# A change to a kernel

A Trainium2 kernel in raw Bass. Each change is traced through the code before it is run; then its result is given, and at the end why.

## The inputs

The reference program's inputs, by name, type and shape:

~~~text
x: float32 [64, 64, 128]
ctx_1024: float32 [64, 64, 128]
g_xattn: float32 [1]
g_ffn: float32 [1]
L0_ffn_shared_w1: float32 [512, 128]
L0_ffn_shared_w2: float32 [128, 512]
L0_ffn_experts_w1: float32 [8, 512, 128]
L0_ffn_experts_w2: float32 [8, 128, 512]
L0_ffn_gate_w: float32 [8, 128]
~~~

## The kernel

This version passes the check below. Parts that the changes do not touch are left out, as marked.

~~~python
import concourse.bass as bass
from concourse import mybir
from contextlib import ExitStack
def flamingo_gated_moe(nc, xP, ctxT, g_both, sw1T, sw2T, w1T, w2T, gateT, outP):
    f32 = mybir.dt.float32
    bf16 = mybir.dt.bfloat16
    i32 = mybir.dt.int32
    u32 = mybir.dt.uint32
    ALU = mybir.AluOpType
    ACT = mybir.ActivationFunctionType
    AX = mybir.AxisListType.X
    ds = bass.ds
    P = 128
    S = 64
    D = 128
    T = xP.shape[1]
    H = sw1T.shape[1]
    E = w1T.shape[1] // H
    STRIP = gateT.shape[1]
    K = 2
    TILES = T // P
    HC = H // P
    G = 4
    GROUPS = TILES // G
    GW = G * D
    GS = G * S
    EPS = 1e-5
    PARTS = 2
    GB = 4
    GC = 6
    STAGES = 3
    STAGE_TILES = (K * GB * G, (GROUPS - GB) * G, (GROUPS - GB) * G)
    FIRST_TILES = STAGE_TILES[0] + STAGE_TILES[1]
    KINDS = 4
    SEGMENTS = KINDS * E
    USED = (K * T + E * (P - 1)) // P
    def whole_pairs(tiles):
        return -(-(tiles * P - E * (2 * P - 1)) // (2 * P))
    PAIRS = whole_pairs(FIRST_TILES)
    FULL = 2 * PAIRS
    EARLY = 2 * whole_pairs(STAGE_TILES[0])
    FIRST_DONE = FIRST_TILES + E - 1
    GC_DONE = FIRST_DONE + (GC - GB) * G
    SPARE = USED - K * TILES
    P_SHIFT = P.bit_length() - 1
    PADS = E + SPARE
    REGION = T + P
    RANKED = 8
    ID, TOP, AT = D, D + 1, D + 1 + RANKED
    ROW = AT + RANKED
    X_RING = 12
    W_RING = 8
    Y_RING = 12
    H_SLOTS = 6
    SET = 4
    X_SETS = 3
    T_AHEAD = 6
    COMBINE_AT = FIRST_DONE + 3
    POWERS2 = 4
    LAST = GROUPS - 1
    LATE = LAST - 1
    sets = [range(max(0, a), min(USED, a + SET)) for a in range(FULL % SET - SET, USED, SET)]
    SETS = len(sets)
    set_of = {b: s for s, blocks in enumerate(sets) for b in blocks}
    set_from = {blocks[0]: s for s, blocks in enumerate(sets)}
    WEIGHTS = PAIRS + USED - FULL
    def weights_of(b):
        return b // 2 if b < FULL else b - PAIRS
    def first_of(i):
        return 2 * i if i < PAIRS else i + PAIRS
    def last_with(b):
        return b | 1 if b < FULL else b
    UP_BANKS, Y_BANKS = ((1, 2), (1, 2, 5, 6)), ((3, 7), (3, 7, 4))
    def bank_of(b, banks):
        return banks[0][b % len(banks[0])] if b < EARLY else banks[1][(b - EARLY) % len(banks[1])]
    def earlier(b, banks):
        return max((a for a in range(b) if bank_of(a, banks) == bank_of(b, banks)), default=-1)
    def up_ahead(b):
        return 2 if b < EARLY else 3
    LOADS = ((0, 1), (1, 2), (2, 4), (4, 6), (6, 8))
    load_of = [next(i for i, (a, b) in enumerate(LOADS) if a <= g < b) for g in range(GROUPS)]
    stack = ExitStack()
    with stack:
        def sb(name, shape, dt=f32):
            return stack.enter_context(nc.sbuf_tensor(name, shape, dt))
        def sem(name):
            return stack.enter_context(nc.semaphore(name))
        x_dram = nc.dram_tensor("expert_rows", ((E + 1) * REGION, ROW), f32, kind="Internal").ap()
        y_dram = nc.dram_tensor("y_rows", (K * T + PADS * P, D), f32, kind="Internal").ap()
        y_by_token = [y_dram[k * T:(k + 1) * T, :].rearrange("(p c) d -> p (c d)", p=P) for k in range(K)]
        xres = sb("xres", [P, T])
        kT = sb("kT", [D, T])
        nT = sb("nT", [D, T])
        n = sb("n", [P, TILES, ROW])
        pad = sb("pad", [P, PADS, ROW])
        sw1 = sb("sw1", [D, H])
        sw2 = sb("sw2", [P, HC * D])
        w2 = sb("w2", [P, E * HC * D])
        w1_ring = sb("w1_ring", [D, W_RING, H])
        gT = sb("gT", [D, STRIP])
        strips = sb("strips", [P, P])
        ident = sb("ident", [P, P])
        mask = sb("mask", [P, S])
        ident_b = sb("ident_b", [P, P], bf16)
        ident_s = sb("ident_s", [P, G, S], bf16)
        before = sb("before", [P, P], bf16)
        not_before = sb("not_before", [P, P], bf16)
        ones = sb("ones", [P, P], bf16)
        expert_row = sb("expert_row", [P, E], u32)
        region_row = sb("region_row", [P, SEGMENTS - E])
        region_share = sb("region_share", [P, PARTS, E, G], bf16)
        block_start = sb("block_start", [P, USED])
        expert_step = sb("expert_step", [P, SEGMENTS])
        ones_s = sb("ones_s", [P, SEGMENTS])
        tanh_g = sb("tanh_g", [P, 2])
        stats = sb("stats", [P, 2, 2, G, 6])
        mv = sb("mv", [P, GROUPS + 3, 2, G, 2])
        var_eps = sb("var_eps", [P, GROUPS + 3, 2, G])
        rstd = sb("rstd", [P, GROUPS + 3, 2, G])
        shift = sb("shift", [P, GROUPS + 3, 2, G])
        neg_mean = sb("neg_mean", [P, GROUPS + 3, 2, G])
        half_bits = sb("half_bits", [P, 2, 2, G], i32)
        square = sb("square", [P, 2, 2, G])
        minus_half = sb("minus_half", [P, G])
        warm = sb("warm", [P, 512], bf16)
        unused = sb("unused", [P, 2])
        q = sb("q", [P, 2, GW])
        scores = sb("scores", [P, 2, GS])
        sT = sb("sT", [P, 2, HC, GW])
        pick = sb("pick", [P, GROUPS, G, K, E])
        tally = sb("tally", [P, G + PARTS * E * (G + 1)], bf16)
        so_far = tally[:, 0:PARTS * E * (G + 1)].rearrange("p (e t) -> p e t", t=G + 1)
        to_add = tally[:, G:].rearrange("p (e t) -> p e t", t=G + 1)
        restart = sb("restart", [P, PARTS * E, G + 1], bf16)
        placed = sb("placed", [P, G, K, E])
        slot = sb("slot", [P, TILES, K], i32)
        second_at = sb("second_at", [P, (GROUPS - GB) * G])
        offset_at = sb("offset_at", [P, (GROUPS - GB) * G, E])
        offset = sb("offset", [P, (GROUPS - GB) * G])
        count = sb("count", [P, PARTS * E])
        count_gc = sb("count_gc", [P, E])
        count_early = sb("count_early", [P, E])
        capped = sb("capped", [P, 1 + E])
        taken = sb("taken", [P, E])
        base = sb("base", [P, 1])
        until = sb("until", [P, SEGMENTS - E])
        rows_i = sb("rows_i", [P, SEGMENTS], i32)
        rows = sb("rows", [P, SEGMENTS])
        length = sb("length", [P, SEGMENTS])
        starts = sb("starts", [P, SEGMENTS + 1])
        upto = sb("upto", [P, SEGMENTS])
        gain = sb("gain", [P, SEGMENTS])
        end_row = sb("end_row", [1, E], i32)
        passed = sb("passed", [P, (USED - FULL) * SEGMENTS])
        steps = sb("steps", [P, (USED - FULL) * SEGMENTS])
        gained = sb("gained", [1, (USED - FULL) * SEGMENTS])
        expert_of = sb("expert_of", [P, USED])
        row_f = sb("row_f", [1, USED])
        row_at = sb("row_at", [1, USED], i32)
        weight_at = sb("weight_at", [1, USED], i32)
        is_second = sb("is_second", [P, USED])
        gap = sb("gap", [P, USED])
        side = sb("side", [P, USED])
        margin = sb("margin", [P, USED])
        half_g = sb("half_g", [P, 1])
        tanh_gap = sb("tanh_gap", [P, USED])
        gate = sb("gate", [P, USED])
        dest = sb("dest", [P, USED], i32)
        x_ring = sb("x_ring", [P, X_RING, ROW])
        xT = sb("xT", [D, X_SETS, SET * P])
        hT = sb("hT", [P, H_SLOTS, H])
        y = sb("y", [P, Y_RING, D])
        bank = [stack.enter_context(nc.psum_tensor(f"bank{i}", [P, 512], f32)) for i in range(8)]
        ps_q, ps_n = bank[1], bank[2]
        ps_first_q, ps_first_n = [bank[1], bank[6]], [bank[2], bank[3]]
        ps_s = [bank[0], bank[4], bank[7], bank[5], bank[0], bank[7], bank[0], bank[7]]
        COPIED = (4, 5)
        ps_warm = bank[3]
        ps_logit, ps_pos = bank[3][:, 3 * P:3 * P + G * STRIP], bank[3][:, G * E:(1 + PARTS) * G * E]
        ps_strips = bank[2][:, 0:P]
        ps_gc = bank[3][:, (1 + PARTS) * G * E:(1 + PARTS) * G * E + E]
        ps_early = bank[3][:, (1 + PARTS) * G * E + E:(1 + PARTS) * G * E + 2 * E]
        ps_so, ps_sup = [bank[4], bank[7]] * (LATE // 2) + [bank[0]], [bank[5], bank[6]]
        ps_last_sup, ps_last_so = [bank[1], bank[2], bank[5], bank[6]], [bank[1], bank[2]]
        ps_x = bank[0]
        shared = kT
        second_rows = [nT[:, g * GW:(g + 1) * GW] for g in range(LAST)] + [q[:, 0]]
        consts_ready = sem("consts_ready")
        pool_steps = sem("pool_steps")
        cleared = sem("cleared")
        g_in = sem("g_in")
        gT_in = sem("gT_in")
        x_in = [sem(f"x_in{i}") for i in range(len(LOADS))]
        ctx_in = [sem(f"ctx_in{i}") for i in range(len(LOADS))]
        sw_in = sem("sw_in")
        sw2_in = sem("sw2_in")
        w2_in = sem("w2_in")
        tanh_done = sem("tanh_done")
        s_psum = sem("s_psum")
        scores_done = sem("scores_done")
        scores_copied = sem("scores_copied")
        warm_ready = sem("warm_ready")
        stats1_part = sem("stats1_part")
        stats1_done = sem("stats1_done")
        shift1_done = sem("shift1_done")
        q_done = sem("q_done")
        attn_psum = sem("attn_psum")
        x1_done = sem("x1_done")
        stats2_part = sem("stats2_part")
        stats2_done = sem("stats2_done")
        rstd2_done = sem("rstd2_done")
        shift2_done = sem("shift2_done")
        pairs_done = sem("pairs_done")
        n_done = sem("n_done")
        nT_psum = sem("nT_psum")
        nT_done = sem("nT_done")
        strips_psum = sem("strips_psum")
        strips_done = sem("strips_done")
        logit_psum = sem("logit_psum")
        route = sem("route")
        top_done = sem("top_done")
        top_at_done = sem("top_at_done")
        so_far_done = sem("so_far_done")
        pos_psum = sem("pos_psum")
        pos_read = sem("pos_read")
        slots_done = sem("slots_done")
        x_scattered = [sem(f"x_scattered{h}") for h in range(STAGES)]
        count_psum = sem("count_psum")
        count_read = sem("count_read")
        end_row_done = sem("end_row_done")
        tables_done = sem("tables_done")
        padded_out = sem("padded_out")
        gap_done = sem("gap_done")
        gate_done = sem("gate_done")
        sup_psum = sem("sup_psum")
        sT_done = sem("sT_done")
        sdown_done = sem("sdown_done")
        shared_out = sem("shared_out")
        shared_done = sem("shared_done")
        x_loaded = [sem(f"x_loaded{j}") for j in range(X_RING)]
        scattered = [sem(f"scattered{j}") for j in range(Y_RING)]
        w1_in = [sem(f"w1_in{j}") for j in range(W_RING)]
        xT_psum = sem("xT_psum")
        xT_done = sem("xT_done")
        up_psum = sem("up_psum")
        hT_done = sem("hT_done")
        y_psum = sem("y_psum")
        y_done = sem("y_done")
        y_loaded = [[sem(f"y_loaded{k}_{g}") for g in range(GROUPS)] for k in range(K)]
        last_y_loaded = [sem(f"last_y_loaded{half}") for half in range(2)]
        late_summed = sem("late_summed")
        last_added = sem("last_added")
        half_done = sem("half_done")
        out_done = sem("out_done")
        stored = sem("stored")
        def at_least(eng, semaphore, value):
            if value > 0:
                eng.wait_ge(semaphore, value)
        def last_of(s):
            return sets[s][-1] + 1
        def stage_of(g, k):
            return 0 if g < GB else 1 + k
        def ps_up(b):
            return bank[bank_of(b, UP_BANKS)]
        def ps_y(b):
            return bank[bank_of(b, Y_BANKS)][:, 0:D]
        def group(g):
            return slice(g * GW, (g + 1) * GW)
        def tile(g, t):
            return slice(g * GW + t * D, g * GW + (t + 1) * D)
        def half_cols(half):
            return slice(half * GW // 2, (half + 1) * GW // 2)
        def last_cols(half):
            return slice(LAST * GW + half * GW // 2, LAST * GW + (half + 1) * GW // 2)
        def steps_to(g):
            return g + 2
        def tiles_of(half):
            return range(half * G // 2, (half + 1) * G // 2)
        def norms_of(half):
            return slice(half * G // 2, (half + 1) * G // 2)
        def masked(g):
            return scores[:, g] if g < 2 else hT[:, g - 2, 0:GS]
        def scored_in_bank_of(g):
            return max((a for a in range(g) if ps_s[a] is ps_s[g]), default=None)
        def first(g):
            return g, 1
        def second(g):
            return g + 2, 0
# ... lines 289 to 291 left out
            def load_tokens(i):
                a, b = LOADS[i]
                sp.dma_start(xres[:, a * GW:b * GW], xP[:, a * GW:b * GW]).then_inc(x_in[i], 16)
            def load_context(i):
                a, b = LOADS[i]
                sp.dma_start(kT[:, a * GW:b * GW], ctxT[:, a * GW:b * GW]).then_inc(ctx_in[i], 16)
# ... lines 298 to 316 left out
            def fill_end(e):
                sp.reg_load(end_reg[e % 2], end_row[0:1, e:e + 1])
                at = sp.snap(end_reg[e % 2], min_val=e * REGION, max_val=e * REGION + T)
                sp.dma_start(x_dram[ds(at, P), :], pad[:, e, :]).then_inc(padded_out, 16)
# ... lines 321 to 329 left out
            def load_x(s):
                at_least(sp, xT_psum, s - X_SETS + 1)
                at_least(sp, gap_done, s - X_SETS + 1)
                for i, b in enumerate(sets[s]):
                    j = s % X_SETS * SET + i
                    sp.reg_load(row_reg[i % 2], row_at[0:1, b:b + 1])
                    at = sp.snap(row_reg[i % 2], min_val=0, max_val=E * REGION + (SPARE - 1) * P)
                    sp.dma_start(x_ring[:, j], x_dram[ds(at, P), :]).then_inc(x_loaded[j], 16)
            def y_complete(until):
                for j in range(Y_RING):
                    sp.wait_ge(scattered[j], 16 * len(range(j, until, Y_RING)))
            def load_y(k, g):
                sp.dma_start(second_rows[g] if k else kT[:, group(g)], y_by_token[k][:, group(g)]).then_inc(y_loaded[k][g], 16)
            def store(g):
                sp.wait_ge(out_done, g + 1)
                sp.dma_start(outP[:, group(g)], xres[:, group(g)]).then_inc(stored, 16)
# ... lines 346 to 396 left out
            def chained(instruction):
                step[0] += 1
                instruction.then_inc(pool_steps, 1)
                pool.wait_ge(pool_steps, step[0])
# ... lines 401 to 417 left out
            def norm(slot_kind, some, done):
                slot, kind = slot_kind
                chained(pool.tensor_tensor(rstd[:, slot, kind, some], var_eps[:, slot, kind, some], minus_half[:, some], ALU.pow))
                pool.tensor_tensor(shift[:, slot, kind, some], neg_mean[:, slot, kind, some], rstd[:, slot, kind, some],
                                   ALU.mult).then_inc(done, 1)
            def norm1_half(half):
                pool.wait_ge(stats1_done, half + 1)
                norm(first(0), norms_of(half), shift1_done)
            def norm2_half(half):
                pool.wait_ge(stats2_done, half + 1)
                norm(second(0), norms_of(half), shift2_done)
            def norm1(g):
                pool.wait_ge(stats1_done, steps_to(g))
                norm(first(g), slice(0, G), shift1_done)
            def norm2(g):
                pool.wait_ge(stats2_done, steps_to(g))
                norm(second(g), slice(0, G), shift2_done)
# ... lines 435 to 451 left out
            def block_constants():
                chained(pool.iota(block_start[:, :], pattern=[[P, USED]], base=0, channel_multiplier=0,
                                  allow_small_or_imprecise_dtypes=True))
                pool.wait_ge(cleared, 1)
                chained(pool.iota(pad[:, :, ID], pattern=[[P, PADS]], base=K * T, channel_multiplier=1,
                                  allow_small_or_imprecise_dtypes=True))
                pool.memset(unused[:, 0:1], 0.0).then_inc(consts_ready, 1)
            def scatter_x(g, t, k):
                i = g * G + t
                pool.indirect_dma_start(out=x_dram[:, :],
                                        out_offset=bass.IndirectOffsetOnAxis(ap=slot[:, i, k:k + 1], axis=0),
                                        in_=n[:, i, :], in_offset=None).then_inc(x_scattered[stage_of(g, k)], 16)
# ... lines 464 to 483 left out
            def scatter_y(b):
                j = b % Y_RING
                pool.wait_ge(y_done, b + 1)
                pool.indirect_dma_start(out=y_dram[:, :],
                                        out_offset=bass.IndirectOffsetOnAxis(ap=dest[:, b:b + 1], axis=0),
                                        in_=y[:, j], in_offset=None).then_inc(scattered[j], 16)
# ... lines 490 to 497 left out
        def _(act):
# ... lines 499 to 527 left out
            def copy_scores(g):
                act.wait_ge(s_psum, g + 1)
                act.activation(masked(g), ps_s[g][:, 0:GS], ACT.Copy).then_inc(scores_copied, 1)
            def evacuate_first_nT(half):
                act.wait_ge(nT_psum, half + 1)
                act.activation(nT[:, half_cols(half)], ps_first_n[half][:, half_cols(half)], ACT.Copy).then_inc(nT_done, 1)
            def evacuate_nT(g):
                act.wait_ge(nT_psum, steps_to(g))
                act.activation(nT[:, group(g)], ps_n[:, :], ACT.Copy).then_inc(nT_done, 1)
            def evacuate_strips(g):
                act.wait_ge(strips_psum, g + 1)
                at_least(act, logit_psum, g)
                act.activation(strips[:, :], ps_strips, ACT.Copy).then_inc(strips_done, 1)
            def shared_silu(i):
                g = i // HC
                act.wait_ge(sup_psum, i + 1)
                at_least(act, sdown_done, g - 1)
                act.activation(sT[:, g % 2, i % HC], ps_sup[i % 2][:, :], ACT.Silu).then_inc(sT_done, 1)
            def copy_shared(g):
                act.wait_ge(sdown_done, g + 1)
                act.activation(shared[:, group(g)], ps_so[g][:, :], ACT.Copy, scale=tanh_g[:, 1:2]).then_inc(shared_out, 1)
            def tanh_gates():
                act.wait_ge(g_in, 16)
                act.activation(tanh_g[:, :], tanh_g[:, :], ACT.Tanh).then_inc(tanh_done, 1)
                act.wait_ge(tanh_done, 1)
                act.activation(half_g[:, :], tanh_g[:, 1:2], ACT.Copy, scale=0.5).then_inc(tanh_done, 1)
                act.wait_ge(tanh_done, 2)
# ... lines 555 to 640 left out
            def set_gates(s):
                act.wait_ge(gap_done, s + 1)
                cols = slice(sets[s][0], last_of(s))
                act.activation(tanh_gap[:, cols], gap[:, cols], ACT.Tanh, scale=0.5).then_inc(gate_done, 1)
                act.wait_ge(gate_done, 2 * s + 1)
                act.activation(gate[:, cols], tanh_gap[:, cols], ACT.Identity, bias=half_g[:, :], scale=half_g[:, :])\
                    .then_inc(gate_done, 1)
            def silu(b):
                act.wait_ge(up_psum, b + 1)
                at_least(act, y_psum, last_with(b - H_SLOTS) + 1 if b >= H_SLOTS else 0)
                act.activation(hT[:, b % H_SLOTS], ps_up(b)[:, :], ACT.Silu).then_inc(hT_done, 1)
            def evacuate_y(b):
                act.wait_ge(y_psum, b + 1)
                at_least(act, scattered[b % Y_RING], 16 * (b // Y_RING))
                act.wait_ge(gate_done, 2 * (set_of[b] + 1))
                act.activation(y[:, b % Y_RING], ps_y(b), ACT.Copy, scale=gate[:, b:b + 1]).then_inc(y_done, 1)
# ... lines 657 to 674 left out
        def _(dve):
            step = [0]
            def chained(instruction):
                step[0] += 1
                instruction.then_inc(route, 1)
                dve.wait_ge(route, step[0])
            def mean_variance(g, slot_kind, which, part_done):
                slot, kind = slot_kind
                for t in range(G):
                    dve.bn_stats(stats[:, which, g % 2, t, :], xres[:, tile(g, t)]).then_inc(part_done, 1)
                dve.wait_ge(part_done, G * (2 * g + 1))
                for t in range(G):
                    dve.bn_aggr(mv[:, slot, kind, t, :], stats[:, which, g % 2, t, :]).then_inc(part_done, 1)
                dve.wait_ge(part_done, G * (2 * g + 2))
            def half_mean_variance(half, slot_kind, which, part_done):
                slot, kind = slot_kind
                for t in tiles_of(half):
                    dve.bn_stats(stats[:, which, 0, t, :], xres[:, tile(0, t)]).then_inc(part_done, 1)
                dve.wait_ge(part_done, G * half + G // 2)
                for t in tiles_of(half):
                    dve.bn_aggr(mv[:, slot, kind, t, :], stats[:, which, 0, t, :]).then_inc(part_done, 1)
                dve.wait_ge(part_done, G * (half + 1))
            def for_power(slot_kind, some=slice(0, G)):
                slot, kind = slot_kind
                dve.tensor_scalar(neg_mean[:, slot, kind, some], mv[:, slot, kind, some, 0], -1.0, None, ALU.mult)
                return dve.tensor_scalar(var_eps[:, slot, kind, some], mv[:, slot, kind, some, 1], EPS, None, ALU.add)
            def half_statistics1(half):
                dve.wait_ge(x_in[load_of[0]], 16)
                half_mean_variance(half, first(0), 0, stats1_part)
                for_power(first(0), norms_of(half)).then_inc(stats1_done, 1)
            def half_residual(half):
                dve.wait_ge(tanh_done, 1)
                dve.wait_ge(attn_psum, half + 1)
                dve.scalar_tensor_tensor(out=xres[:, half_cols(half)], in0=ps_first_q[half][:, half_cols(half)], scalar=tanh_g[:, 0:1],
                                         in1=xres[:, half_cols(half)], op0=ALU.mult, op1=ALU.add).then_inc(x1_done, 1)
            def half_statistics2(half):
                dve.wait_ge(x1_done, half + 1)
                half_mean_variance(half, second(0), 1, stats2_part)
                for_power(second(0), norms_of(half)).then_inc(stats2_done, 1)
            def statistics1(g):
                dve.wait_ge(x_in[load_of[g]], 16)
                mean_variance(g, first(g), 0, stats1_part)
                if g < GROUPS // 2:
                    for_power(first(g)).then_inc(stats1_done, 1)
            def norms(slots, kinds):
# ... lines 720 to 728 left out
                return dve.scalar_tensor_tensor(out=shift[:, slots, kinds], in0=mv[:, slots, kinds, :, 0], scalar=-1.0,
                                                in1=out, op0=ALU.mult, op1=ALU.mult)
            def mask_scores(g):
                if g == 0:
                    dve.wait_ge(consts_ready, 1)
                if g in COPIED:
                    dve.wait_ge(scores_copied, COPIED.index(g) + 1)
                else:
                    dve.wait_ge(s_psum, g + 1)
                from_ = masked(g) if g in COPIED else ps_s[g][:, 0:GS]
                dve.tensor_tensor(masked(g).rearrange("p (t d) -> p t d", d=S), from_.rearrange("p (t d) -> p t d", d=S),
                                  mask[:, :].unsqueeze(1).to_broadcast([P, G, S]), ALU.mult).then_inc(scores_done, 1)
            def residual(g):
                dve.wait_ge(attn_psum, steps_to(g))
                dve.scalar_tensor_tensor(out=xres[:, group(g)], in0=ps_q[:, :], scalar=tanh_g[:, 0:1],
                                         in1=xres[:, group(g)], op0=ALU.mult, op1=ALU.add).then_inc(x1_done, 1)
            def statistics2(g):
                dve.wait_ge(x1_done, steps_to(g))
                mean_variance(g, second(g), 1, stats2_part)
                if g < POWERS2:
                    for_power(second(g)).then_inc(stats2_done, 1)
            def add_shared(g):
                dve.wait_ge(shared_out, g + 1)
                dve.tensor_tensor(xres[:, group(g)], xres[:, group(g)], shared[:, group(g)], ALU.add).then_inc(shared_done, 1)
            def choose(g):
                tiles = slice(g * G, (g + 1) * G)
                if g == 0:
                    dve.wait_ge(consts_ready, 2)
                dve.wait_ge(logit_psum, g + 1)
                for i in range(g * G, (g + 1) * G):
                    dve.max(out=n[:, i, TOP:TOP + RANKED], in_=ps_logit[:, i % G * STRIP:i % G * STRIP + E]).then_inc(top_done, 1)
                dve.wait_ge(top_done, G * (g + 1))
                for i in range(g * G, (g + 1) * G):
                    dve.max_index(out=n[:, i, AT:AT + RANKED].bitcast(u32), in_max=n[:, i, TOP:TOP + RANKED],
                                  in_values=ps_logit[:, i % G * STRIP:i % G * STRIP + E]).then_inc(top_at_done, 1)
                dve.wait_ge(top_at_done, G * (g + 1))
                chained(dve.tensor_tensor(pick[:, g],
                                          n[:, tiles, AT:AT + K].bitcast(u32).unsqueeze(3).to_broadcast([P, G, K, E]),
                                          expert_row[:, :].unsqueeze(1).unsqueeze(1).to_broadcast([P, G, K, E]),
                                          ALU.is_equal))
                apart = E if g < GB else PARTS * E
                if g < GB:
                    chained(dve.tensor_tensor(to_add[:, 0:E, 1:].rearrange("p e t -> p t e"), pick[:, g, :, 0], pick[:, g, :, 1],
                                              ALU.add))
                else:
                    chained(dve.tensor_copy(to_add[:, :, 1:].rearrange("p e t -> p t e"),
                                            pick[:, g].rearrange("p t k e -> p t (k e)")))
                dve.tensor_tensor_scan(so_far[:, 0:apart].rearrange("p e t -> p (e t)"),
                                       restart[:, 0:apart].rearrange("p e t -> p (e t)"),
                                       to_add[:, 0:apart].rearrange("p e t -> p (e t)"), 0.0, ALU.mult, ALU.add)\
                    .then_inc(so_far_done, 1)
            def place(g):
                tiles = slice(g * G, (g + 1) * G)
                apart = E if g < GB else PARTS * E
                dve.wait_ge(pos_psum, g + 1)
                if g == GC - 1:
                    chained(dve.tensor_copy(count_gc[:, :], ps_gc))
                if g == GB - 1:
                    chained(dve.tensor_copy(count_early[:, :], ps_early))
                at = ps_pos[:, 0:apart * G].rearrange("p (e t) -> p t e", t=G)
                if g < GB:
                    dve.tensor_tensor(placed[:, :, :, :], pick[:, g], at.unsqueeze(2).to_broadcast([P, G, K, E]), ALU.mult)\
                        .then_inc(pos_read, 1)
                else:
                    dve.tensor_tensor(placed[:, :, :, :].rearrange("p t k e -> p t (k e)"),
                                      pick[:, g].rearrange("p t k e -> p t (k e)"), at, ALU.mult).then_inc(pos_read, 1)
                dve.wait_ge(pos_read, g + 1)
                if g < GB:
                    dve.tensor_reduce(slot[:, tiles, :], placed[:, :, :, :], AX, ALU.max).then_inc(slots_done, 1)
                else:
                    dve.tensor_reduce(slot[:, tiles, 0], placed[:, :, 0, :], AX, ALU.max).then_inc(slots_done, 1)
                    chained(dve.tensor_reduce(second_at[:, (g - GB) * G:(g - GB + 1) * G], placed[:, :, 1, :], AX, ALU.max))
            def count_rows():
                dve.wait_ge(count_psum, 1)
                dve.tensor_copy(count[:, :], ps_pos[:, 0:PARTS * E]).then_inc(count_read, 1)
                dve.wait_ge(count_read, 1)
            def place_second():
                chained(dve.tensor_tensor(offset_at[:, :, :], pick[:, GB:, :, 1, :].rearrange("p g t e -> p (g t) e"),
                                          count[:, 0:E].unsqueeze(1).to_broadcast([P, (GROUPS - GB) * G, E]), ALU.mult))
                chained(dve.tensor_reduce(offset[:, :], offset_at[:, :, :], AX, ALU.add))
                dve.tensor_tensor(slot[:, GB * G:, 1], second_at[:, :], offset[:, :], ALU.add).then_inc(slots_done, 1)
            def whole_blocks(segments, shift):
                chained(dve.tensor_scalar(rows_i[:, segments], rows_i[:, segments], shift, shift, ALU.logical_shift_right,
                                          ALU.logical_shift_left))
                chained(dve.tensor_copy(rows[:, segments], rows_i[:, segments]))
            def look_up(lo, hi, segments, moved):
                used = hi - lo
                cells = used * segments
                as_table = lambda t: t[:, 0:cells].rearrange("p (b s) -> p b s", s=segments)
                chained(dve.tensor_tensor(as_table(passed), upto[:, 0:segments].unsqueeze(1).to_broadcast([P, used, segments]),
                                          block_start[:, lo:hi].unsqueeze(2).to_broadcast([P, used, segments]), ALU.is_le))
                chained(dve.tensor_tensor(as_table(steps), as_table(passed),
                                          expert_step[:, 0:segments].unsqueeze(1).to_broadcast([P, used, segments]), ALU.mult))
                chained(dve.tensor_reduce(expert_of[:, lo:hi], as_table(steps), AX, ALU.add))
                chained(dve.tensor_tensor(as_table(gained), as_table(passed)[0:1],
                                          gain[0:1, 0:segments].unsqueeze(1).to_broadcast([1, used, segments]), ALU.mult))
                chained(dve.tensor_reduce(row_f[:, lo:hi], as_table(gained), AX, ALU.add))
                if moved is None:
                    chained(dve.tensor_tensor(row_at[:, lo:hi], row_f[:, lo:hi], block_start[0:1, lo:hi], ALU.add))
                else:
                    chained(dve.scalar_tensor_tensor(out=row_at[:, lo:hi], in0=row_f[:, lo:hi], scalar=moved,
                                                     in1=block_start[0:1, lo:hi], op0=ALU.add, op1=ALU.add))
                dve.tensor_scalar(weight_at[:, lo:hi], expert_of[0:1, lo:hi], float(E - 1), float(H), ALU.min, ALU.mult)\
                    .then_inc(tables_done, 1)
            def tables_early():
                dve.wait_ge(consts_ready, 3)
                chained(dve.tensor_copy(rows_i[:, 0:E], count_early[:, :]))
                whole_blocks(slice(0, E), P_SHIFT + 1)
                chained(dve.tensor_scalar(gain[:, 0:E], rows[:, 0:E], -1.0, float(REGION), ALU.mult, ALU.add))
                chained(dve.tensor_tensor_scan(upto[:, 0:E], ones_s[:, 0:E], rows[:, 0:E], 0.0, ALU.mult, ALU.add))
                look_up(0, EARLY, E, None)
            def early_rows():
                chained(dve.tensor_scalar(capped[:, 1:], upto[:, 0:E], float(EARLY * P), None, ALU.min))
                chained(dve.tensor_tensor(taken[:, :], capped[:, 1:], capped[:, 0:E], ALU.subtract))
                chained(dve.tensor_scalar(base[:, :], taken[:, 0:1], -float(EARLY * P), None, ALU.add))
                chained(dve.tensor_tensor(starts[:, 0:E], region_row[:, 0:E], taken[:, :], ALU.add))
            def tables_full():
                chained(dve.tensor_copy(rows_i[:, 0:E], count[:, 0:E]))
                whole_blocks(slice(0, E), P_SHIFT + 1)
                chained(dve.tensor_tensor(length[:, 0:E], rows[:, 0:E], taken[:, :], ALU.subtract))
                chained(dve.tensor_tensor(gain[:, 0:E - 1], starts[:, 1:E], starts[:, 0:E - 1], ALU.subtract))
                chained(dve.tensor_tensor(gain[:, 0:E - 1], gain[:, 0:E - 1], length[:, 0:E - 1], ALU.subtract))
                chained(dve.tensor_tensor_scan(upto[:, 0:E], ones_s[:, 0:E], length[:, 0:E], float(EARLY * P), ALU.mult, ALU.add))
                look_up(EARLY, FULL, E, base[0:1, :])
            def region_ends():
                first, total = slice(0, E), slice(2 * E, 3 * E)
                chained(dve.tensor_copy(until[:, first], count[:, 0:E]))
                chained(dve.tensor_tensor(until[:, E:2 * E], count[:, 0:E], count_gc[:, :], ALU.add))
                chained(dve.tensor_tensor(until[:, total], count[:, 0:E], count[:, E:], ALU.add))
                dve.tensor_tensor(end_row[:, :], until[0:1, total], region_row[0:1, 0:E], ALU.add).then_inc(end_row_done, 1)
            def tables_rest():
                chained(dve.tensor_scalar(rows_i[:, E:], until[:, :], float(P - 1), None, ALU.add))
                whole_blocks(slice(E, SEGMENTS), P_SHIFT)
                chained(dve.tensor_tensor(length[:, E:], rows[:, E:], rows[:, 0:SEGMENTS - E], ALU.subtract))
                chained(dve.tensor_tensor(starts[:, E:SEGMENTS], region_row[:, :], rows[:, 0:SEGMENTS - E], ALU.add))
                chained(dve.tensor_tensor(gain[:, :], starts[:, 1:], starts[:, 0:SEGMENTS], ALU.subtract))
                chained(dve.tensor_tensor(gain[:, :], gain[:, :], length[:, :], ALU.subtract))
                chained(dve.tensor_tensor_scan(upto[:, :], ones_s[:, :], length[:, :], float(EARLY * P), ALU.mult, ALU.add))
                look_up(FULL, USED, SEGMENTS, base[0:1, :])
            dve.memset(warm[:, :], 0.0).then_inc(warm_ready, 1)
            chained(dve.memset(restart[:, :, :], 1.0))
            chained(dve.memset(restart[:, :, 0:1], 0.0))
            chained(dve.memset(so_far[:, :, G:], 0.0))
            dve.memset(ones_s[:, :], 1.0)
            dve.memset(starts[:, SEGMENTS:], float(E * REGION))
            dve.memset(capped[:, 0:1], 0.0)
            dve.memset(expert_step[:, :], 1.0)
            chained(dve.memset(pad[:, :, :], 0.0))
            dve.memset(expert_step[:, :].rearrange("p (i e) -> p i e", e=E)[:, :, E - 1], float(1 - E))
            chained(dve.memset(pad[:, :, AT:AT + RANKED], -1.0))
            dve.memset(expert_step[:, SEGMENTS - 1:], 0.0).then_inc(cleared, 1)
            half_statistics1(0)
            half_statistics1(1)
            mask_scores(0)
            statistics1(1)
            half_residual(0)
            half_statistics2(0)
            half_residual(1)
            half_statistics2(1)
            mask_scores(1)
            mask_scores(2)
            statistics1(2)
            statistics1(3)
            mask_scores(3)
            choose(0)
            residual(1)
            place(0)
            statistics2(1)
            statistics1(4)
            residual(2)
            statistics2(2)
            mask_scores(4)
            statistics1(5)
            mask_scores(5)
            norms(slice(4, 6), slice(1, 2)).then_inc(pairs_done, 1)
            mask_scores(6)
            residual(3)
            mask_scores(7)
            statistics2(3)
            statistics1(6)
            residual(4)
            choose(1)
            place(1)
            residual(5)
            statistics2(4)
            statistics2(5)
            statistics1(7)
            norms(slice(6, 8), slice(0, 2)).then_inc(pairs_done, 1)
            choose(2)
            place(2)
            residual(6)
            statistics2(6)
            choose(3)
            residual(7)
            place(3)
            statistics2(7)
            choose(4)
            norms(slice(8, 10), slice(0, 1)).then_inc(pairs_done, 1)
            place(4)
            tables_early()
            choose(5)
            place(5)
            choose(6)
            place(6)
            def copy_xT(s):
                blocks = len(sets[s])
                dve.wait_ge(xT_psum, s + 1)
                at_least(dve, up_psum, last_of(s - X_SETS) if s >= X_SETS else 0)
                dve.tensor_copy(xT[:, s % X_SETS, 0:blocks * P], ps_x[:, 0:blocks * P]).then_inc(xT_done, 1)
            def gate_gaps(s):
                blocks = len(sets[s])
                cols = slice(sets[s][0], last_of(s))
                ring = slice(s % X_SETS * SET, s % X_SETS * SET + blocks)
                chained(dve.tensor_tensor(is_second[:, cols], x_ring[:, ring, AT + 1].bitcast(u32), expert_of[:, cols], ALU.is_equal))
                chained(dve.tensor_tensor(margin[:, cols], x_ring[:, ring, TOP], x_ring[:, ring, TOP + 1], ALU.subtract))
                chained(dve.scalar_tensor_tensor(out=dest[:, cols], in0=is_second[:, cols], scalar=float(T),
                                                 in1=x_ring[:, ring, ID], op0=ALU.mult, op1=ALU.add))
                chained(dve.tensor_scalar(side[:, cols], is_second[:, cols], -2.0, 1.0, ALU.mult, ALU.add))
                dve.tensor_tensor(gap[:, cols], side[:, cols], margin[:, cols], ALU.mult).then_inc(gap_done, 1)
            def add_first(g):
                dve.wait_ge(y_loaded[0][g], 16)
                dve.tensor_tensor(xres[:, group(g)], xres[:, group(g)], kT[:, group(g)], ALU.add).then_inc(half_done, 1)
            def add_second(g):
                dve.wait_ge(half_done, g + 1)
                dve.wait_ge(y_loaded[1][g], 16)
                dve.tensor_tensor(xres[:, group(g)], xres[:, group(g)], second_rows[g], ALU.add).then_inc(out_done, 1)
            choose(LAST)
            copy_xT(0)
            place(LAST)
            gate_gaps(0)
            copy_xT(1)
            count_rows()
            gate_gaps(1)
            place_second()
            early_rows()
            tables_full()
            region_ends()
            for b in range(-T_AHEAD, USED):
                if b + T_AHEAD in set_from:
                    if set_from[b + T_AHEAD] > 1:
                        copy_xT(set_from[b + T_AHEAD])
                        gate_gaps(set_from[b + T_AHEAD])
                    if set_from[b + T_AHEAD] == X_SETS:
                        tables_rest()
                    if 0 <= set_from[b + T_AHEAD] - 2 < LATE:
                        add_shared(set_from[b + T_AHEAD] - 2)
                if COMBINE_AT + 3 <= b < COMBINE_AT + 3 + GB:
                    add_first(b - COMBINE_AT - 3)
                    add_second(b - COMBINE_AT - 3)
            def add_last_half(half):
                cols = last_cols(half)
                dve.wait_ge(last_y_loaded[half], 16)
                dve.wait_ge(half_done, GROUPS + half)
                dve.tensor_tensor(xres[:, cols], xres[:, cols], second_rows[LAST][:, half_cols(half)], ALU.add)\
                    .then_inc(half_done, 1)
            def add_last_shared(half):
                cols = last_cols(half)
                dve.wait_ge(half_done, GROUPS + 1 + half)
                dve.wait_ge(sdown_done, GROUPS + half)
                dve.scalar_tensor_tensor(out=xres[:, cols], in0=ps_last_so[half][:, half_cols(half)], scalar=tanh_g[:, 1:2],
                                         in1=xres[:, cols], op0=ALU.mult, op1=ALU.add).then_inc(last_added, 1)
            def add_late():
                dve.wait_ge(half_done, LATE + 1)
                dve.wait_ge(y_loaded[1][LATE], 16)
                dve.tensor_tensor(xres[:, group(LATE)], xres[:, group(LATE)], second_rows[LATE], ALU.add)\
                    .then_inc(late_summed, 1)
            def add_late_shared():
                dve.wait_ge(late_summed, 1)
                dve.wait_ge(sdown_done, LATE + 1)
                dve.scalar_tensor_tensor(out=xres[:, group(LATE)], in0=ps_so[LATE][:, :], scalar=tanh_g[:, 1:2],
                                         in1=xres[:, group(LATE)], op0=ALU.mult, op1=ALU.add).then_inc(out_done, 1)
            for g in range(GB, GROUPS):
                add_first(g)
            for g in range(GB, LATE):
                add_second(g)
            add_late()
            add_last_half(0)
            add_last_half(1)
            add_late_shared()
            add_last_shared(0)
            add_last_shared(1)
        @block.tensor
        def _(pe):
            def score(g):
                pe.wait_ge(ctx_in[load_of[g]], 16)
                if g == 0:
                    pe.wait_ge(consts_ready, 1)
                if scored_in_bank_of(g) in COPIED:
                    pe.wait_ge(scores_copied, COPIED.index(scored_in_bank_of(g)) + 1)
                elif scored_in_bank_of(g) is not None:
                    pe.wait_ge(scores_done, scored_in_bank_of(g) + 1)
                pe.matmul(ps_s[g][:, 0:GS], ident_b[:, :], ident_s[:, :, :].rearrange("p t d -> p (t d)"), start=True, stop=False,
                          skip_group_check=True)
                for t in range(G):
                    for half in range(P // S):
                        at = g * GW + t * P + half * S
                        k_s = kT[:, at:at + S]
                        last = pe.matmul(ps_s[g][half * S:(half + 1) * S, t * S:(t + 1) * S], k_s, k_s, start=False,
                                         stop=(t == G - 1), skip_group_check=True)
                last.then_inc(s_psum, 1)
            def apply_scores(g):
                pe.wait_ge(scores_done, g + 1)
                if g > 0:
                    pe.wait_ge(x1_done, steps_to(g - 1))
                for t in range(G):
                    out = ps_first_q[t // (G // 2)] if g == 0 else ps_q
                    pe.wait_ge(q_done, G * g + t + 1)
                    cols = slice(t * P, (t + 1) * P)
                    for half in range(P // S):
                        rows = slice(half * S, (half + 1) * S)
                        last = pe.matmul(out[rows, cols], masked(g)[rows, t * S:(t + 1) * S], q[rows, g % 2, cols],
                                         start=True, stop=True)
                    if g == 0 and t == G // 2 - 1:
                        last.then_inc(attn_psum, 1)
                last.then_inc(attn_psum, 1)
            def transpose_first(half):
                for t in tiles_of(half):
                    pe.wait_ge(n_done, t + 1)
                    last = pe.transpose(ps_first_n[half][:, t * P:(t + 1) * P], n[:, t, 0:D], ident[:, :])
                last.then_inc(nT_psum, 1)
            def transpose_n(g):
                pe.wait_ge(strips_done, g)
                for t in range(G):
                    pe.wait_ge(n_done, G * g + t + 1)
                    last = pe.transpose(ps_n[:, t * P:(t + 1) * P], n[:, g * G + t, 0:D], ident[:, :])
                last.then_inc(nT_psum, 1)
            def logit_strips(g):
                if g == 0:
                    pe.wait_ge(gT_in, 16)
                pe.wait_ge(nT_done, steps_to(g))
                for t in range(G):
                    last = pe.matmul(ps_strips[t * STRIP:(t + 1) * STRIP, :], gT[:, :], nT[:, tile(g, t)], start=True, stop=True)
                last.then_inc(strips_psum, 1)
            def logits(g):
                pe.wait_ge(strips_done, g + 1)
                at_least(pe, pos_read, g)
                pe.transpose(ps_logit, strips[:, :], ident[:, :]).then_inc(logit_psum, 1)
            def positions(g):
                if g == 0:
                    pe.wait_ge(consts_ready, 2)
                pe.wait_ge(so_far_done, g + 1)
                apart = E if g < GB else PARTS * E
                out = ps_pos[:, 0:apart * G].rearrange("p (e t) -> p e t", t=G)
                pe.matmul(out, before[:, :], so_far[:, 0:apart, 1:], start=True, stop=False)
                pe.matmul(out, not_before[:, :], so_far[:, 0:apart, 0:G], start=False, stop=False)
                share = region_share[:, :, :, :].rearrange("p a e t -> p (a e) t")[:, 0:apart]
                last = pe.matmul(out, ones[:, :], share, start=False, stop=True)
                if g == GB - 1:
                    last = pe.matmul(ps_early, ones[:, :], so_far[:, 0:E, G], start=True, stop=True)
                if g == GC - 1:
                    last = pe.matmul(ps_gc, ones[:, :], so_far[:, E:, G], start=True, stop=True)
                last.then_inc(pos_psum, 1)
            def counts():
                pe.wait_ge(pos_read, GROUPS)
                pe.matmul(ps_pos[:, 0:PARTS * E], ones[:, :], so_far[:, :, G], start=True, stop=True)\
                    .then_inc(count_psum, 1)
            def shared_up(i):
                pe.wait_ge(nT_done, steps_to(i // HC))
                at_least(pe, sT_done, i - 1)
                c = i % HC
                pe.matmul(ps_sup[i % 2][:, :], sw1[:, c * P:(c + 1) * P], nT[:, group(i // HC)],
                          start=True, stop=True).then_inc(sup_psum, 1)
            def shared_up_half(i, half):
                if (i, half) == (0, 0):
                    pe.wait_ge(sw_in, 16)
                    pe.wait_ge(scores_done, 4)
                if (i, half) == (1, 0):
                    pe.wait_ge(x1_done, 2)
                pe.wait_ge(nT_done, half + 1)
                last = pe.matmul(ps_sup[i][:, half_cols(half)], sw1[:, i * P:(i + 1) * P], nT[:, half_cols(half)],
                                 start=True, stop=True)
                if half == 1:
                    last.then_inc(sup_psum, 1)
            def shared_down(g, t):
                cols = slice(t * P, (t + 1) * P)
                pe.wait_ge(sT_done, HC * (g + 1))
                if (g, t) == (0, 0):
                    pe.wait_ge(sw2_in, 16)
                    pe.wait_ge(scores_done, 2)
                if (g, t) == (1, 0):
                    pe.wait_ge(scores_done, 8)
                at_least(pe, shared_out, g - 1)
                for c in range(HC):
                    last = pe.matmul(ps_so[g][:, cols], sT[:, g % 2, c, cols], sw2[:, c * D:(c + 1) * D],
                                     start=(c == 0), stop=(c == HC - 1))
                if t == G - 1:
                    last.then_inc(sdown_done, 1)
            def keep_warm(times):
                for _ in range(times):
                    pe.matmul(ps_warm[:, :], warm[:, 0:P], warm[:, :], start=True, stop=True)
            pe.wait_ge(warm_ready, 1)
            keep_warm(8)
            score(0)
            score(1)
            score(2)
            apply_scores(0)
            score(3)
            keep_warm(5)
            transpose_first(0)
            shared_up_half(0, 0)
            shared_up_half(1, 0)
            transpose_first(1)
            shared_up_half(0, 1)
            logit_strips(0)
            shared_up_half(1, 1)
            logits(0)
            apply_scores(1)
            shared_up(2)
            score(4)
            positions(0)
            shared_up(3)
            score(5)
            shared_down(0, 0)
            apply_scores(2)
            score(6)
            shared_down(0, 1)
            score(7)
            transpose_n(1)
            apply_scores(3)
            shared_down(0, 2)
            logit_strips(1)
            shared_up(4)
            logits(1)
            shared_up(5)
            shared_down(0, 3)
            transpose_n(2)
            shared_up(6)
            apply_scores(4)
            shared_up(7)
            logit_strips(2)
            apply_scores(5)
            shared_down(1, 0)
            positions(1)
            shared_up(8)
            shared_up(9)
            shared_down(1, 1)
            logits(2)
            shared_up(10)
            shared_down(1, 2)
            transpose_n(3)
            shared_up(11)
            shared_down(1, 3)
            logit_strips(3)
            shared_down(2, 0)
            shared_up(12)
            shared_up(13)
            apply_scores(6)
            positions(2)
            shared_up(14)
            shared_down(2, 1)
            shared_down(2, 2)
            transpose_n(4)
            logits(3)
            shared_down(2, 3)
            apply_scores(7)
            shared_up(15)
            logit_strips(4)
            positions(3)
            shared_up(16)
            shared_down(3, 0)
            shared_up(17)
            logits(4)
            shared_up(18)
            shared_down(3, 1)
            transpose_n(5)
            shared_down(3, 2)
            shared_up(19)
            positions(4)
            shared_down(3, 3)
            logit_strips(5)
            shared_up(20)
            shared_up(21)
            shared_down(4, 0)
            shared_down(4, 1)
            logits(5)
            transpose_n(6)
            shared_up(22)
            shared_up(23)
            shared_down(4, 2)
            positions(5)
            logit_strips(6)
            shared_up(24)
            logits(6)
            shared_down(4, 3)
            shared_up(25)
            transpose_n(7)
            shared_down(5, 0)
            shared_down(5, 1)
            def transpose_rows(s):
                if s == 0:
                    pe.wait_ge(scores_done, GROUPS)
                at_least(pe, xT_done, s)
                for i, b in enumerate(sets[s]):
                    j = s % X_SETS * SET + i
                    earlier = sum(1 for r in range(s % X_SETS, s, X_SETS) if len(sets[r]) > i)
                    pe.wait_ge(x_loaded[j], 16 * (earlier + 1))
                    last = pe.transpose(ps_x[:, i * P:(i + 1) * P], x_ring[:, j, 0:D], ident[:, :])
                last.then_inc(xT_psum, 1)
            weight_reg = [pe.alloc_register(f"pe_weight{i}") for i in range(4)]
            def set_weights(b):
                pe.reg_load(weight_reg[b % 4], weight_at[0:1, b:b + 1])
            def up(b):
                s = set_of[b]
                w = weights_of(b)
                pe.wait_ge(xT_done, s + 1)
                pe.wait_ge(w1_in[w % W_RING], 16 * (w // W_RING + 1))
                if earlier(b, UP_BANKS) >= 0:
                    pe.wait_ge(hT_done, earlier(b, UP_BANKS) + 1)
# ... lines 1237 to 1250 left out
            def hidden(b, c):
                if b < FULL:
                    at = (c % (HC // 2)) * 2 * P + (b % 2) * P
                    return hT[:, (b - b % 2 + c // (HC // 2)) % H_SLOTS, at:at + P]
                return hT[:, b % H_SLOTS, c * P:(c + 1) * P]
# ... lines 1256 to 1314 left out
def kernel(**inputs):
# ... lines 1316 to 1318 left out
    P = 128
    x = np.asarray(inputs["x"])
    B, S, D = x.shape
    T = B * S
    w1, w2 = np.asarray(inputs["L0_ffn_experts_w1"]), np.asarray(inputs["L0_ffn_experts_w2"])
    sw1, sw2 = np.asarray(inputs["L0_ffn_shared_w1"]), np.asarray(inputs["L0_ffn_shared_w2"])
    E, H, _ = w1.shape
# ... lines 1326 to 1337 left out
    for name, a in laid_out.items():
        a = np.ascontiguousarray(a)
        arrays[f"in_{name}"] = a
        args.append(nc.dram_tensor(f"in_{name}", a.shape, mybir.dt.from_np(a.dtype), kind="ExternalInput").ap())
    out = nc.dram_tensor("out", (P, T), mybir.dt.float32, kind="ExternalOutput").ap()
# ... lines 1343 to 1346 left out
~~~

## The check

Each version is built for the chip and then run in the instruction-level simulator with its race detector on. The run must end, and the outputs must be finite and agree with the reference within bounds. A version can fail by a data race, a semaphore race, a deadlock, NaN or inf, wrong values, a read of memory that it has not written, or a refusal by the build. The simulator fills memory that was never written with NaN and refuses most reads of bytes that still belong to an earlier tile. The race detector takes semaphore waits and drains, with what follows from them, as order. Queue order serves between TensorE's matmuls and transposes, except in the row-tile case below; on another engine it does not order a compute instruction's write after an earlier compute instruction's read, whatever the distance. It also counts as data races, when nothing orders them, two engines on one PSUM bank and 32-partition quadrant, reads included; two matmuls from different row tiles of one tiling mode into one bank and quadrant; and two Pool instructions in which different Q7 cores both read or both write the same 16 partitions, the cores being counted from each operand's start partition. A wait on an engine's compute instruction covers its earlier compute instructions. Most reads of SBUF or PSUM bytes last written under another tensor's name are refused, padding included.

## Change 1, to the kernel above

~~~diff
--- before.py
+++ after.py
@@ -172,8 +172,8 @@
         y = sb("y", [P, Y_RING, D])
         bank = [stack.enter_context(nc.psum_tensor(f"bank{i}", [P, 512], f32)) for i in range(8)]
         ps_q, ps_n = bank[1], bank[2]
-        ps_first_q, ps_first_n = [bank[1], bank[6]], [bank[2], bank[3]]
-        ps_s = [bank[0], bank[4], bank[7], bank[5], bank[0], bank[7], bank[0], bank[7]]
+        ps_first_q, ps_first_n = [bank[1], bank[6]], [bank[2], bank[1]]
+        ps_s = [bank[0], bank[4], bank[7], bank[0], bank[0], bank[7], bank[0], bank[7]]
         COPIED = (4, 5)
         ps_warm = bank[3]
         ps_logit, ps_pos = bank[3][:, 3 * P:3 * P + G * STRIP], bank[3][:, G * E:(1 + PARTS) * G * E]
@@ -887,9 +887,9 @@
             half_statistics2(1)
             mask_scores(1)
             mask_scores(2)
+            mask_scores(3)
             statistics1(2)
             statistics1(3)
-            mask_scores(3)
             choose(0)
             residual(1)
             place(0)
@@ -1091,7 +1091,6 @@
             def shared_up_half(i, half):
                 if (i, half) == (0, 0):
                     pe.wait_ge(sw_in, 16)
-                    pe.wait_ge(scores_done, 4)
                 if (i, half) == (1, 0):
                     pe.wait_ge(x1_done, 2)
                 pe.wait_ge(nT_done, half + 1)
@@ -1119,15 +1118,17 @@
             pe.wait_ge(warm_ready, 1)
             keep_warm(8)
             score(0)
+            apply_scores(0)
             score(1)
             score(2)
-            apply_scores(0)
             score(3)
-            keep_warm(5)
+            keep_warm(4)
             transpose_first(0)
+            keep_warm(2)
             shared_up_half(0, 0)
             shared_up_half(1, 0)
             transpose_first(1)
+            keep_warm(2)
             shared_up_half(0, 1)
             logit_strips(0)
             shared_up_half(1, 1)
~~~

### Trace

1. Hunks in order.
 - `ps_first_n[1]` moves from bank 3 to bank 1, and `ps_s[3]` from bank 5 to bank 0.
 - DVE: `mask_scores(3)` moves ahead of `statistics1(2)` and `statistics1(3)`.
 - PE: `shared_up_half(0, 0)` loses `pe.wait_ge(scores_done, 4)`.
 - PE main list: `apply_scores(0)` moves before `score(1)`. `keep_warm(5)` becomes 4, and two `keep_warm(2)` calls (bank 3) are added after `transpose_first(0)` and `transpose_first(1)`.

2. Bank 1, first write. `apply_scores(0)` writes bank 1 columns 0:256 for t=0,1, and DVE reads them in `half_residual(0)`. `transpose_first(1)` now writes bank 1 columns 256:512 on all partitions. The PSUM page of the Trainium skill says that disjoint columns of one bank and quadrant still collide. Can PE write while DVE reads? On the PE queue `shared_up_half(1, 0)` comes before `transpose_first(1)` and holds `pe.wait_ge(x1_done, 2)`. `x1_done` reaches 2 only after both half residuals. The read is over, and the second half's tiles depend on that residual anyway.

3. Bank 1, evacuation and reuse. ACT reads `ps_first_n[1][:, 256:512]` after `nT_psum` 2, then increments `nT_done` to 2. The next bank 1 writer is `apply_scores(1)`, whose own waits (`scores_done` 2, `x1_done` 2, `q_done`) do not name `nT_done`. Could it overtake ACT? Ahead of it on PE, `shared_up_half(0, 1)` executes `pe.wait_ge(nT_done, half + 1)` with value 2, and `logit_strips(0)` waits for `steps_to(0)` = 2. DVE next reads bank 1 in `residual(1)` after `attn_psum` 3, which follows those waits. No pair on bank 1 is left open.

4. Transposed data in bank 1. The columns match: `transpose_first(1)` writes t=2,3 at 256:512 and `half_cols(1)` is 256:512. The fp32 transposes accumulate nothing, and the earlier attention product has already been consumed. All values read were written under the name `bank1`.

5. Bank 0 with three early users: scores 0, 3 and 4.
 - `scored_in_bank_of(3)` is now 0, not in `COPIED`, so `score(3)` waits `scores_done` 1, after DVE's read for `mask_scores(0)`.
 - `scored_in_bank_of(4)` becomes 3, giving a wait for `scores_done` 4, after `mask_scores(3)`.
 - `scored_in_bank_of(6)` remains 4: it waits `scores_copied` 1. Group 7 remains on 5, with `scores_copied` 2.
 The full-width first matmul of `score(3)` has `start=True`, so stale bits and values of group 0 are cleared and overwritten before accumulation. Nothing is carried over.

6. Removed wait on `scores_done` 4. It kept the old `score(3)` read of bank 5 ahead of `ps_sup[0]`, which is bank 5. Who uses bank 5 earlier now? `ps_s` contains no bank 5, `ps_first_q` uses 1 and 6, and the warmers use 3. So `shared_up_half(0, 0)` is its first printed PE write. Bank 6 stays behind `x1_done` 2. Bank 4 has `scores_done` 2 in `shared_down(0, 0)`, and bank 7 has `scores_done` 8 in `shared_down(1, 0)`. The removed wait guarded nothing else printed: `sw_in` and `nT_done` still cover the operands.

7. Is there a cycle? PE: `score(0)` gives `s_psum` 1; `apply_scores(0)` waits `scores_done` 1 and `q_done` 1 to 4. DVE: both first statistics, `mask_scores(0)`, `statistics1(1)`, then `half_residual(0)` on `attn_psum` 1. None of these DVE steps needs `score(1)` or later. PE continues through scores 1, 2, 3, whose waits are context loads and `scores_done` 1. DVE's masks 1, 2, 3 follow `half_statistics2(1)` and need `s_psum` 2, 3, 4, all issued before `transpose_first(0)`. `score(4)`'s wait for 4 is met before DVE reaches `choose(0)`. The queues advance. The source of `q_done` (centre_and_scale) is partly left out.

8. DVE move. `mask_scores(3)` writes `hT[:, 1, 0:GS]`, still long before the experts. The `scores_done` order stays 0,1,2,3,4, and `stats1_part` counts keep their order, since no statistics call changed place relative to another. The neighbours touch `xres`, `stats` and `mv`, not `hT`.

9. Warmers. Each writes all of bank 3 from `warm`, set before `warm_ready`. With `ps_first_n[1]` gone, no other engine reads bank 3 until `choose(0)`, after `logit_psum` 1. The last `keep_warm(2)` precedes `logits(0)` on the PE queue, and matmuls complete in program order, so the logits are not overwritten.

10. Weighing. No open fault emerges. The riskiest new access is `transpose_first(1)` in bank 1, closed in front by `pe.wait_ge(x1_done, 2)` and behind by `pe.wait_ge(nT_done, half + 1)`. The forecast is that the version passes; the remaining doubt lies in the left-out normalise lines.

Verdict before the run: it passes the check (chance of passing: 90 in 100).

### Result

The version passed the check.

## Why change 1 passed

A near version failed with a data race:

~~~text
PsumBankConflict: PSUM bank conflict (core 0): Activation READ(bank3) and the earlier PE WRITE(bank3) both use PSUM bank 3, partitions 0-31, and nothing orders them: the earlier instruction is PE instruction #66 and engine Activation is only synchronized with PE instructions through #64.
Prior Instruction I-3581 :  PE Matmult out=[dt.float32@bank3_set:[[512, 128], [1, 512]]] in=[dt.bfloat16@warm_set:[[512, 128], [1, 512]], dt.bfloat16@warm_set:[[512, 128], [1, 128]]] start_tensor_calc=True stop_tensor_calc=True tile_size=(128, 128) tile_position=(0, 0) 
[cut]
~~~

From that version to this one:

~~~diff
--- before.py
+++ after.py
@@ -173,5 +173,5 @@
         bank = [stack.enter_context(nc.psum_tensor(f"bank{i}", [P, 512], f32)) for i in range(8)]
         ps_q, ps_n = bank[1], bank[2]
-        ps_first_q, ps_first_n = [bank[1], bank[6]], [bank[2], bank[3]]
+        ps_first_q, ps_first_n = [bank[1], bank[6]], [bank[2], bank[1]]
         ps_s = [bank[0], bank[4], bank[7], bank[0], bank[0], bank[7], bank[0], bank[7]]
         COPIED = (4, 5)
~~~

The place most easily broken is bank 3. The new `keep_warm(2)` after `transpose_first(1)` writes all 512 columns of `ps_warm = bank[3]`, just when ACT runs `evacuate_first_nT(1)`. That activation waits only `act.wait_ge(nT_psum, half + 1)`, satisfied by the last transpose, so nothing orders it against the matmuls of that `keep_warm(2)`.

The near version differs in one line, which still had `ps_first_n = [bank[2], bank[3]]`. Its message fits: a PE matmul from `warm_set` into bank 3 (#66), an Activation read of bank 3, synchronised through #64 only. Counting matmuls and transposes from the start of the PE list, the last transpose of `transpose_first(1)` is the 64th, so #65 and #66 are that `keep_warm(2)`. Here `[bank[2], bank[1]]` moves the evacuation to bank 1. The next printed reader of bank 3 is `choose(0)`, after `logit_psum` 1, and `logits(0)` follows the warmers on PE, whose matmuls complete in order.

Bank 1 is safe in turn: `pe.wait_ge(x1_done, 2)` in `shared_up_half(1, 0)` precedes the transposes, and `pe.wait_ge(nT_done, half + 1)` in `shared_up_half(0, 1)` precedes `apply_scores(1)`.

The deciding rule, one bank and quadrant for two unordered engines, is in the PSUM page and the message. In the kernel before the change, `keep_warm(5)` came before both transposes, and no warmer is printed after them.

On a chip. No chip run of this version is shown, and a pass in the simulator leaves that open.

The trace in hindsight. Step 9 decided it: it saw that "With `ps_first_n[1]` gone" the warmers have no unordered reader in bank 3, the very conflict the near version reports. Steps 2 and 3 close the replacement bank. Step 8 is false in "The neighbours touch `xres`, `stats` and `mv`, not `hT`": the instruction before is `mask_scores(2)`, which writes `hT[:, 0, 0:GS]`; it is disjoint from `hT[:, 1, 0:GS]`, so no harm. Step 7 left the source of `q_done` to partly unprinted lines, and step 10 kept its doubt there; the pass settles that doubt for the simulator.

To carry over. When filler matmuls are added after a producing matmul or transpose, check whether another engine may still be evacuating the bank they write, since its wait covers the producer and the PE work before it, not PE work issued later.
